# A change to a kernel

A Trainium2 kernel in raw Bass. Each change is traced through the code before it is run; then its result is given, and at the end why.

## The inputs

From the reference program:

~~~python
kernel_name = 'mk_flamingo_gated_d2_seqx_r8_3d45a7'
~~~

The reference program's inputs, by name, type and shape:

~~~text
x: float32 [8, 128, 512]
ctx_4096: float32 [8, 128, 512]
mask_1x1xSxS2_ff0: float32 [1, 1, 128, 128]
g_xattn: float32 [2]
g_ffn: float32 [2]
L0_ffn_W_base: float32 [512, 512]
L0_ffn_b_base: float32 [512]
L0_ffn_W_gate: float32 [8, 512]
L0_ffn_A: float32 [8, 16, 512]
L0_ffn_B: float32 [8, 512, 16]
L1_xattn_Wq: float32 [4096, 512]
L1_xattn_Wk: float32 [1024, 512]
L1_xattn_Wv: float32 [1024, 512]
L1_xattn_Wo: float32 [512, 4096]
L1_xattn_q_norm_w: float32 [128]
L1_xattn_k_norm_w: float32 [128]
L1_ffn_lora_A: float32 [8, 16, 512]
L1_ffn_lora_B: float32 [8, 512, 16]
L1_ffn_W: float32 [512, 512]
L1_ffn_bias: float32 [512]
L1_ffn_lora_weights: float32 [8]
~~~

## The kernel

This version passes the check below. Parts that the changes do not touch are left out, as marked.

~~~python
from contextlib import ExitStack
import concourse.bass as bass
from concourse import mybir
F32 = mybir.dt.float32
F32R = mybir.dt.float32r
ALU = mybir.AluOpType
ACT = mybir.ActivationFunctionType
AX = mybir.AxisListType
P = 128
B = 8
D = 512
CH = D // P
G = 8
HG = 4
E = 8
R = 16
ER = E * R
TOPK = 9
NEG = -(2.0 ** 127)
LN_EPS = 1e-5
RMS_EPS = 1e-5
(K_FWD, K_FWD_SW, V_ODD, V_ODD_SW, W_ODD, C_INV1, C_INV2,
 E_INV1, E_INV2, O_INV1, O_INV2, HOLD, IDENT) = range(13)
N_DFT = 13
def need(eng, sem, value, hold=False):
    if isinstance(value, int) and value <= 0:
        return
    eng.wait_ge(sem, value)
    if hold and not isinstance(value, int):
        eng.nop(nofuse=True)
def cols(start, n):
    return slice(start, start + n) if isinstance(start, int) else bass.ds(start, n)
def flamingo_kernel(nc, x, ctx_n, ctx_t, mask, gates, dft_d, wbase_d, wag_d, bb_d, bcat_d,
                    wq_d, wkv_d, wo_d, qn_d, kn_d, lA_d, lB_d, lw_d, w1_d, b1_d, out):
    with ExitStack() as top:
        def sem(name):
            return top.enter_context(nc.semaphore(name))
        def sb(stack, name, shape, dt=F32):
            return stack.enter_context(nc.sbuf_tensor(name, shape, dt))
        bank = [top.enter_context(nc.psum_tensor(f"bank{i}", [P, 512], F32)) for i in range(8)]
# ... lines 41 to 53 left out
def phase_a(nc, sem, sb, bank, xres, nT_hi, nT_lo, cT_hi, cT_lo, gate, ident, neghalf,
            x, ctx_n, ctx_t, gates, dft_d, wbase_d, wag_d, bb_d, bcat_d):
    with ExitStack() as st:
# ... lines 57 to 154 left out
        PICK = 5
        ROUTE = 7
        def xb(b):
            return xres[:, cols(b * D, D)]
        def looped(eng, slot):
            slot(0, True, False)
            slot(1, True, True)
            with eng.Fori(2, B) as b:
                slot(b, True, True)
            slot(B, False, True)
        with nc.Block() as block:
            @block.sync
            def _(sp):
                sp.dma_start(xb(0), x[0]).then_inc(ld_x[0], 16)
                sp.dma_start(ctxn[:, 0:D], ctx_n[0]).then_inc(ld_c[0], 16)
                sp.dma_start(dft[:], dft_d[:]).then_inc(ld_dft, 16)
                sp.dma_start(xres[:, D:].rearrange("p (b d) -> p b d", d=D),
                             x[1:].rearrange("b p d -> p b d")).then_inc(ld_x[1], 16)
                sp.dma_start(ctxn[:, D:].rearrange("p (b d) -> p b d", d=D),
                             ctx_n[1:].rearrange("b p d -> p b d")).then_inc(ld_c[1], 16)
                sp.dma_start(ctxt[:], ctx_t[:]).then_inc(ld_ct, 16)
            @block.gpsimd
            def _(pool):
                pool.memset(neghalf[:], -0.5).then_inc(consts, 1)
                pool.memset(ninth[:], NEG).then_inc(consts, 1)
                pool.memset(lg[:], NEG).then_inc(consts, 1)
                pool.memset(two[:], NEG).then_inc(consts, 1)
                pool.wait_ge(consts, 4)
                def inverse_root(stats, root, mv, rstd, n):
                    need(pool, stats, 2 * n + 2, hold=True)
                    pool.tensor_scalar(mv[:, 1:2], mv[:, 1:2], LN_EPS, None, ALU.add).then_inc(root, 1)
                    need(pool, root, 2 * n + 1)
                    pool.tensor_tensor(rstd[:], mv[:, 1:2], neghalf[:, 0:1], ALU.pow).then_inc(root, 1)
                def slot(b, f, h):
                    if h:
                        inverse_root(h_stats, h_root, h_mv, h_rstd, b - 1)
                        need(pool, h_norm, b)
                        pool.tensor_tensor(xb(b - 1), xb(b - 1), bb[:], ALU.add).then_inc(h_bias, 1)
                        inverse_root(g_stats, g_root, g_mv, g_rstd, b - 1)
                    if f:
                        need(pool, picked, PICK * b + PICK)
                        need(pool, w_trans, b)
                        pool.tensor_tensor(wlagn[:], wlag[:],
                                           wrec[:].unsqueeze(2).broadcast_to([P, CH, P]),
                                           ALU.mult).then_inc(w_norm, 1)
                        if isinstance(b, int) and b == 0:
                            pool.wait_ge(ld_ct, 16)
                        here = cols(b * P, P)
                        pool.tensor_copy(cT_hi[:, :, here], ctxt[:, :, here]).then_inc(ct_hi, 1)
                        need(pool, ct_hi, b + 1)
                        pool.tensor_tensor(cT_lo[:, :, here], ctxt[:, :, here], cT_hi[:, :, here].bitcast(F32),
                                           ALU.subtract).then_inc(ct_lo, 1)
                inverse_root(f_stats, f_root, f_mv, f_rstd, 0)
                need(pool, bias_gated, 1)
                def slot_pool(b, f, h):
                    slot(b, f, h)
                    if f and not (isinstance(b, int) and b >= B - 1):
                        inverse_root(f_stats, f_root, f_mv, f_rstd, b + 1)
                slot_pool(0, True, False)
                slot_pool(1, True, True)
                with pool.Fori(2, B - 1) as b:
                    slot_pool(b, True, True)
                slot_pool(B - 1, True, True)
                slot_pool(B, False, True)
            @block.scalar
            def _(act):
                act.dma_start(gates_in[:], gates[:]).then_inc(ld_g, 16)
                act.dma_start(wbase[:], wbase_d[:]).then_inc(ld_w[0], 16)
                act.dma_start(wag[:], wag_d[:]).then_inc(ld_w[1], 16)
                act.dma_start(bcat[:], bcat_d[:]).then_inc(ld_w[2], 16)
                act.dma_start(bb[:], bb_d[:]).then_inc(ld_w[3], 16)
                act.wait_ge(ld_g, 16)
                act.activation(gate[:], gates_in[:], ACT.Tanh).then_inc(tanhed, 1)
                def slot(b, f, h):
                    if f:
                        for i in range(4):
                            need(act, k_fwd, 4 * b + i + 1)
                            if i == 0:
                                need(act, o_prod, 4 * b)
                            act.activation(kf[:, i, :], bank[1 + i][:], ACT.Copy).then_inc(k_copied, 1)
                    if h:
                        need(act, h_trans, b)
                        act.activation(n1T[:].rearrange("p c t -> p (c t)"), bank[5][:],
                                       ACT.Copy).then_inc(h_copied, 1)
                    if f:
                        need(act, corr, b + 1)
                        need(act, picked, PICK * b + 3)
                        for j in range(CH):
                            act.activation(elag[:, j, :], bank[1][:, j * P:(j + 1) * P], ACT.Exp,
                                           bias=ntop[:, j:j + 1]).then_inc(e_lag, 1)
                    if h:
                        need(act, h_step, ROUTE * (b - 1) + 3)
                        act.activation(eg[:], lg[:, 0:E], ACT.Exp, bias=nlg[:]).then_inc(h_exp, 1)
                        need(act, hw_trans, b)
                        act.activation(hwT[:], bank[5][:, 0:P], ACT.Copy).then_inc(hw_copied, 1)
                    if f:
                        need(act, w_trans, b + 1)
                        act.activation(wT[:], bank[2][:], ACT.Copy).then_inc(w_copied, 1)
                    if h:
                        need(act, g_trans, b)
                        act.activation(nT_hi[:, :, cols((b - 1) * P, P)],
                                       bank[5][:].rearrange("p (c t) -> p c t", c=CH),
                                       ACT.Copy).then_inc(g_hi, 1)
                looped(act, slot)
            @block.tensor
# ... lines 260 to 330 left out
            def _(dve):
                dve.wait_ge(tanhed, 1)
                dve.wait_ge(ld_w[3], 16)
                dve.tensor_scalar(bb[:], bb[:], gate[:, 1:2], None, ALU.mult).then_inc(bias_gated, 1)
                def statistics(src, stat, mv, done, n):
                    dve.bn_stats(stat[:], src).then_inc(done, 1)
                    need(dve, done, 2 * n + 1, hold=True)
                    dve.bn_aggr(mv[:], stat[:]).then_inc(done, 1)
                def normalise(dst, src, mv, rstd, root, done, n):
                    need(dve, root, 2 * n + 2)
                    dve.tensor_scalar(dst[:], src, mv[:, 0:1], rstd[:], ALU.subtract, ALU.mult).then_inc(done, 1)
                def pick_lags(b):
                    need(dve, corr, b + 1, hold=True)
                    for j in range(CH):
                        t = dve.max(top8[:, j, :], bank[1][:, j * P:(j + 1) * P])
                    t.then_inc(picked, 1)
                    need(dve, picked, PICK * b + 1)
                    dve.tensor_scalar(ntop[:], top8[:, :, 0], -1.0, None, ALU.mult).then_inc(picked, 1)
                    for j in range(CH):
                        t = dve.match_replace(rest8[:, j, :], top8[:, j, :], bank[1][:, j * P:(j + 1) * P], NEG)
                    t.then_inc(picked, 1)
                    need(dve, picked, PICK * b + 3, hold=True)
                    for j in range(CH):
                        t = dve.max(next8[:, j, :], rest8[:, j, :])
                    t.then_inc(lag9, 1)
                    need(dve, lag9, 3 * b + 1)
                    dve.tensor_copy(ninth[:, :, 0], next8[:, :, 0]).then_inc(lag9, 1)
                    need(dve, lag9, 3 * b + 2, hold=True)
                    for j in range(CH):
                        t = dve.match_replace(rest9[:, j, :], ninth[:, j, :], rest8[:, j, :], NEG)
# ... lines 361 to 364 left out
                    for j in range(CH):
                        t = dve.scalar_tensor_tensor(wlag[:, j, :], rest9[:, j, :], NEG, elag[:, j, :],
                                                     ALU.is_equal, ALU.mult, accum_out=wsum[:, j:j + 1])
                    t.then_inc(picked, 1)
                    need(dve, picked, PICK * b + 4)
                    dve.reciprocal(wrec[:], wsum[:]).then_inc(picked, 1)
                def route(b):
                    n = ROUTE * b
                    need(dve, h_low, b + 1)
                    dve.tensor_copy(lg[:, 0:E], bank[7][:, ER:ER + E]).then_inc(h_step, 1)
                    need(dve, h_step, n + 1, hold=True)
                    dve.max(lg8[:], lg[:, 0:E]).then_inc(h_step, 1)
                    need(dve, h_step, n + 2)
                    dve.tensor_scalar(nlg[:], lg8[:, 0:1], -1.0, None, ALU.mult).then_inc(h_step, 1)
                    dve.tensor_copy(two[:, 0:2], lg8[:, 0:2]).then_inc(h_step, 1)
                    need(dve, h_step, n + 4, hold=True)
                    dve.match_replace(lgr[:], two[:], lg[:], NEG).then_inc(h_step, 1)
                    need(dve, h_step, n + 5)
                    need(dve, h_exp, b + 1)
                    dve.scalar_tensor_tensor(rw[:], lgr[:, 0:E], NEG, eg[:], ALU.is_equal, ALU.mult,
                                             accum_out=rsum[:]).then_inc(h_step, 1)
                    need(dve, h_step, n + 6)
                    dve.reciprocal(rrec[:], rsum[:]).then_inc(routed, 1)
                    need(dve, routed, 2 * b + 1)
                    dve.tensor_scalar(rwn[:], rw[:], rrec[:], None, ALU.mult).then_inc(routed, 1)
                    need(dve, routed, 2 * b + 2)
                    dve.tensor_tensor(hw[:].rearrange("p (e r) -> p e r", e=E),
                                      bank[7][:, 0:ER].rearrange("p (e r) -> p e r", e=E),
                                      rwn[:].unsqueeze(2).broadcast_to([P, E, R]), ALU.mult).then_inc(h_step, 1)
                def slot(b, f, h, more):
                    if f:
                        need(dve, q_fwd, b + 1)
                        need(dve, corr, b)
                        need(dve, k_copied, 4 * b + 1)
                        dve.tensor_tensor(prod1[:], bank[0][:], kf[:, 0, :], ALU.mult).then_inc(c_prod, 1)
                        need(dve, k_copied, 4 * b + 2)
                        dve.tensor_tensor(prod2[:], bank[0][:], kf[:, 1, :], ALU.mult).then_inc(c_prod, 1)
                    if f:
                        pick_lags(b)
                    if h:
                        route(b - 1)
                        need(dve, h_out, b)
                        need(dve, h_bias, b)
                        dve.scalar_tensor_tensor(xb(b - 1), bank[6][:], gate[:, 1:2], xb(b - 1),
                                                 ALU.mult, ALU.add).then_inc(h_added, 1)
                        need(dve, h_added, b, hold=True)
                        statistics(xb(b - 1), g_stat, g_mv, g_stats, b - 1)
                    if f:
                        need(dve, w_fwd, 2 * b + 1)
                        dve.tensor_tensor(op[:, 0, :], bank[3][:], kf[:, 0, :], ALU.mult).then_inc(o_prod, 1)
                        dve.tensor_tensor(op[:, 1, :], bank[3][:], kf[:, 1, :], ALU.mult).then_inc(o_prod, 1)
                        need(dve, w_fwd, 2 * b + 2)
                        dve.tensor_tensor(op[:, 2, :], bank[4][:], kf[:, 2, :], ALU.mult).then_inc(o_prod, 1)
                        dve.tensor_tensor(op[:, 3, :], bank[4][:], kf[:, 3, :], ALU.mult).then_inc(o_prod, 1)
                    if h:
                        need(dve, g_trans, b - 1)
                        normalise(n2, xb(b - 1), g_mv, g_rstd, g_root, g_norm, b - 1)
                    if more:
                        statistics(xb(b + 1), f_stat, f_mv, f_stats, b + 1)
                    if f:
                        need(dve, f_out, b + 1)
                        dve.scalar_tensor_tensor(xb(b), bank[0][:], gate[:, 0:1], xb(b),
                                                 ALU.mult, ALU.add).then_inc(f_added, 1)
                        need(dve, f_added, b + 1, hold=True)
                        statistics(xb(b), h_stat, h_mv, h_stats, b)
                    if more:
                        normalise(nx, xb(b + 1), f_mv, f_rstd, f_root, f_norm, b + 1)
                    if f:
                        normalise(n1, xb(b), h_mv, h_rstd, h_root, h_norm, b)
                    if h:
                        need(dve, g_trans, b)
                        need(dve, g_hi, b)
                        dve.tensor_tensor(nT_lo[:, :, cols((b - 1) * P, P)],
                                          bank[5][:].rearrange("p (c t) -> p c t", c=CH),
                                          nT_hi[:, :, cols((b - 1) * P, P)].bitcast(F32),
                                          ALU.subtract).then_inc(g_lo, 1)
                dve.wait_ge(consts, 4)
                dve.wait_ge(ld_dft, 16)
                dve.tensor_copy(ident[:], dft[:, IDENT, :]).then_inc(bias_gated, 1)
                dve.wait_ge(ld_x[0], 16)
                statistics(xb(0), f_stat, f_mv, f_stats, 0)
                normalise(nx, xb(0), f_mv, f_rstd, f_root, f_norm, 0)
                dve.wait_ge(ld_x[1], 16)
                slot(0, True, False, True)
                slot(1, True, True, True)
                with dve.Fori(2, B - 1) as b:
                    slot(b, True, True, True)
                slot(B - 1, True, True, False)
                slot(B, False, True, False)
def phase_c(nc, sem, sb, bank, xres, nT_hi, nT_lo, cT_hi, cT_lo, gate, ident, neghalf,
            mask, wq_d, wkv_d, wo_d, qn_d, kn_d):
    LAG = 4
    N = G * B
    with ExitStack() as st:
        qT_hi = sb(st, "qT_hi", [P, HG, B * P], F32R)
        qT_lo = sb(st, "qT_lo", [P, HG, B * P], F32R)
        kT_hi = sb(st, "kT_hi", [P, B * P], F32R)
        kT_lo = sb(st, "kT_lo", [P, B * P], F32R)
        v_hi = sb(st, "v_hi", [P, B * P], F32R)
        v_lo = sb(st, "v_lo", [P, B * P], F32R)
        wq_raw = sb(st, "wq_raw", [P, HG, CH * P])
        wq_hi = sb(st, "wq_hi", [P, HG, CH * P], F32R)
        wq_lo = sb(st, "wq_lo", [P, HG, CH * P], F32R)
        wo_raw = sb(st, "wo_raw", [P, HG, D])
        wo_hi = sb(st, "wo_hi", [P, HG, D], F32R)
        wo_lo = sb(st, "wo_lo", [P, HG, D], F32R)
        wkv_raw = sb(st, "wkv_raw", [P, CH * 2 * P])
        wkv_hi = sb(st, "wkv_hi", [P, CH * 2 * P], F32R)
        wkv_lo = sb(st, "wkv_lo", [P, CH * 2 * P], F32R)
        score = sb(st, "score", [P, HG, P])
        prob = sb(st, "prob", [P, HG, P])
        probn = sb(st, "probn", [P, HG, P])
        pT_hi = sb(st, "pT_hi", [P, HG * P], F32R)
        pT_lo = sb(st, "pT_lo", [P, HG * P], F32R)
        oT_hi = sb(st, "oT_hi", [P, HG * P], F32R)
# ... lines 480 to 485 left out
        norm_w = sb(st, "norm_w", [P, 2])
        wqk = sb(st, "wqk", [P, 1])
        qss = sb(st, "qss", [P, 4])
        rq = sb(st, "rq", [P, HG, B])
# ... lines 490 to 494 left out
        erec = sb(st, "erec", [P, HG])
        s_bank, q_bank, pt_bank, kv_bank, o_bank, y_bank, ss_bank, kt_bank = bank
        ld_mask = sem("c_mask_loaded")
        ld_norm = sem("c_norm_weights_loaded")
        ld_wq = [sem(f"c_wq_loaded{h}") for h in range(HG)]
        ld_wo = [sem(f"c_wo_loaded{h}") for h in range(HG)]
        ld_wkv = sem("c_wkv_loaded")
        ones_set = sem("c_ones_set")
        wqk_done = sem("c_wqk")
        wq_h = sem("c_wq_high")
        wq_l = sem("c_wq_low")
        wo_h = sem("c_wo_high")
        wo_l = sem("c_wo_low")
        wkv_h = sem("c_wkv_high")
        wkv_l = sem("c_wkv_low")
        s_done = sem("c_scores")
        q_done = sem("c_q")
        pt_done = sem("c_probs_turned")
        kv_done = sem("c_kv")
        y_done = sem("c_y")
        o_done = sem("c_o")
        kt_done = sem("c_k_turned")
        ss_done = sem("c_q_squares_summed")
        exped = sem("c_exp")
# ... lines 519 to 523 left out
        o_h = sem("c_o_high")
        k_h = sem("c_k_high")
        masked = sem("c_scores_masked")
        maxed = sem("c_max")
# ... lines 528 to 530 left out
        p_l = sem("c_p_low")
        k_nat = sem("c_k_normed")
        v_l = sem("c_v_low")
        y_add = sem("c_y_added")
        o_l = sem("c_o_low")
        k_l = sem("c_k_low")
        normed = sem("c_probs_normed")
        rq_done = sem("c_rq")
        k_eps = sem("c_k_eps")
        rk_done = sem("c_rk")
        def loops(eng, slot):
            for s in range(B - LAG, B):
                slot(-1, s)
            for s in range(B):
                slot(0, s)
            with eng.Fori(1, G - 1) as g:
                for s in range(B):
                    slot(g, s)
            for s in range(B):
                slot(G - 1, s)
            for s in range(2):
                slot(G, s)
        def on(g, s, ahead):
            return not isinstance(g, int) or 0 <= B * g + s + ahead < N
        def at(s, ahead, n=P, width=1):
            b = (s + ahead) % B
            return slice(b * P, (b + 1) * P)
        with nc.Block() as block:
            @block.sync
            def _(sp):
                def row(d, i):
                    return d[i] if isinstance(i, int) else d[bass.ds(i, 1)].rearrange("a p n -> p (a n)")
                sp.dma_start(wkv_raw[:], wkv_d[0]).then_inc(ld_wkv, 16)
                for h in range(HG):
                    sp.dma_start(wq_raw[:, h, :], wq_d[h]).then_inc(ld_wq[h], 16)
                sp.dma_start(norm_w[:, 0:1], qn_d[:]).then_inc(ld_norm, 16)
                sp.wait_ge(ld_norm, 16)
                sp.dma_start(norm_w[:, 1:2], kn_d[:]).then_inc(ld_norm, 16)
                sp.dma_start(maskt[:], mask[:]).then_inc(ld_mask, 16)
                for h in range(HG):
                    sp.dma_start(wo_raw[:, h, :], wo_d[h]).then_inc(ld_wo[h], 16)
                def refills(g):
                    need(sp, wkv_l, g + 1)
                    sp.dma_start(wkv_raw[:], row(wkv_d, g + 1)).then_inc(ld_wkv, 16)
                    for h in range(HG):
                        need(sp, wq_l, HG * g + h + 1)
                        sp.dma_start(wq_raw[:, h, :], row(wq_d, HG * (g + 1) + h)).then_inc(ld_wq[h], 16)
                    for h in range(HG):
                        need(sp, wo_l, HG * g + h + 1)
                        sp.dma_start(wo_raw[:, h, :], row(wo_d, HG * (g + 1) + h)).then_inc(ld_wo[h], 16)
                refills(0)
                with sp.Fori(1, G - 1) as g:
                    refills(g)
            @block.gpsimd
            def _(pool):
                pool.memset(ones[:], 1.0).then_inc(ones_set, 1)
                def split(raw, hi, lo, high, low, n):
                    pool.tensor_copy(hi, raw).then_inc(high, 1)
                    need(pool, high, n + 1)
                    pool.tensor_tensor(lo, raw, hi.bitcast(F32), ALU.subtract).then_inc(low, 1)
                def split_wq(g, h):
                    need(pool, ld_wq[h], 16 * g + 16)
                    need(pool, q_done, B * (g - 1) + HG + h + 1, hold=True)
                    split(wq_raw[:, h, :], wq_hi[:, h, :], wq_lo[:, h, :], wq_h, wq_l, HG * g + h)
                def split_wkv(g):
                    need(pool, ld_wkv, 16 * g + 16)
                    need(pool, kv_done, B * g, hold=True)
                    split(wkv_raw[:], wkv_hi[:], wkv_lo[:], wkv_h, wkv_l, g)
                def split_wo(g, h):
                    need(pool, ld_wo[h], 16 * g + 16)
                    need(pool, y_done, B * g, hold=True)
                    split(wo_raw[:, h, :], wo_hi[:, h, :], wo_lo[:, h, :], wo_h, wo_l, HG * g + h)
                split_wkv(0)
                for h in range(HG):
                    split_wq(0, h)
                wq_after = {2: (0,), 3: (1,), 4: (2,), 5: (3,)}
                wo_after = {1: (0, 1, 2), 2: (3,)}
                def slot(g, s):
                    n = B * g + s
                    filling = isinstance(g, int) and g < 0
                    following = not filling and on(g, 0, B)
                    if s == 4 and following:
                        split_wkv(g + 1)
                    if on(g, s, LAG):
                        need(pool, k_sq, n + LAG + 1, hold=True)
                        pool.tensor_scalar(kse[:], kss[:], P * RMS_EPS, None, ALU.add).then_inc(k_eps, 1)
                        need(pool, k_eps, n + LAG + 1)
                        need(pool, k_nat, n + LAG)
                        pool.tensor_tensor(rk[:], kse[:], neghalf[:, 0:1], ALU.pow).then_inc(rk_done, 1)
                    if on(g, s, 0):
                        need(pool, recip, n + 1)
                        need(pool, pt_done, n)
                        pool.tensor_tensor(probn[:], prob[:], erec[:].unsqueeze(2).broadcast_to([P, HG, P]),
                                           ALU.mult).then_inc(normed, 1)
                    if on(g, s, LAG):
                        need(pool, ss_out, n + LAG + 1)
                        first = 0 if s >= 4 else 4
                        pool.tensor_tensor(rq[:, s % HG, first:first + 4], qss[:], neghalf[:, 0:4],
                                           ALU.pow).then_inc(rq_done, 1)
                    if following:
                        for h in wq_after.get(s, ()):
                            split_wq(g + 1, h)
                    if not filling and on(g, 0, 0):
                        for h in wo_after.get(s, ()):
                            split_wo(g, h)
                loops(pool, slot)
            @block.scalar
            def _(act):
                def slot(g, s):
                    n = B * g + s
                    if on(g, s, 0):
                        need(act, maxed, n + 1)
                        need(act, normed, n)
                        for h in range(HG):
                            t = act.activation(prob[:, h, :], score[:, h, :], ACT.Exp, bias=nmax[:, h:h + 1],
                                               accum_out=esum[:, h:h + 1])
                        t.then_inc(exped, 1)
                    if on(g, s, LAG):
                        first = 0 if s >= 4 else 4
                        need(act, q_done, n + LAG + 1)
                        act.activation(qT_hi[:, s % HG, first * P:(first + 4) * P], q_bank[:],
                                       ACT.Copy).then_inc(q_h, 1)
                        need(act, ss_done, n + LAG)
                        act.activation(qsq[:], q_bank[:], ACT.Square).then_inc(q_sq, 1)
                    if on(g, s, -1):
                        need(act, pt_done, n)
                        act.activation(pT_hi[:], pt_bank[:], ACT.Copy).then_inc(p_h, 1)
                    if on(g, s, LAG):
                        need(act, kv_done, n + LAG + 1)
                        need(act, k_eps, n + LAG)
                        act.activation(ksq[:], kv_bank[:, 0:P], ACT.Square, accum_out=kss[:]).then_inc(k_sq, 1)
                        act.activation(v_hi[:, at(s, LAG)], kv_bank[:, P:2 * P], ACT.Copy).then_inc(v_h, 1)
                    if on(g, s, -1):
                        need(act, o_done, n)
                        need(act, y_done, n - 1)
                        act.activation(oT_hi[:], o_bank[:], ACT.Copy).then_inc(o_h, 1)
                    if on(g, s, LAG):
                        need(act, kt_done, n + LAG + 1)
                        act.activation(kT_hi[:, at(s, LAG)], kt_bank[:, 0:P], ACT.Copy,
                                       scale=wqk[:]).then_inc(k_h, 1)
                act.wait_ge(wqk_done, 2)
                loops(act, slot)
            @block.tensor
            def _(pe):
                pe.wait_ge(ones_set, 1)
                def three_pass(out, l_hi, l_lo, r_hi, r_lo, start, stop):
                    pe.matmul(out, l_hi, r_hi, start=start, stop=False)
                    pe.matmul(out, l_hi, r_lo, start=False, stop=False)
                    return pe.matmul(out, l_lo, r_hi, start=False, stop=stop)
                def scores(g, s):
                    n = B * g + s
                    need(pe, k_h, n + 1)
                    need(pe, k_l, n + 1)
                    if s % HG == 0:
                        need(pe, q_h, n + HG)
                        need(pe, q_l, n + HG)
                    need(pe, masked, n)
                    for h in range(HG):
                        t = three_pass(s_bank[:, h * P:(h + 1) * P],
                                       qT_hi[:, h, at(s, 0)], qT_lo[:, h, at(s, 0)],
                                       kT_hi[:, at(s, 0)], kT_lo[:, at(s, 0)], True, True)
                    t.then_inc(s_done, 1)
                def project_q(g, s):
                    n, h = B * g + s, s % HG
                    first = 0 if s >= 4 else 4
                    half = slice(first * P, (first + 4) * P)
                    if s >= 4:
                        need(pe, wq_l, HG * (g + 1) + h + 1)
                    need(pe, q_h, n + LAG)
                    need(pe, q_l, n + LAG)
                    need(pe, q_sq, n + LAG)
                    for c in range(CH):
                        w = slice(c * P, (c + 1) * P)
                        t = three_pass(q_bank[:], wq_hi[:, h, w], wq_lo[:, h, w],
                                       nT_hi[:, c, half], nT_lo[:, c, half], c == 0, c == CH - 1)
                    t.then_inc(q_done, 1)
                def turn_probs(g, s):
                    n = B * g + s
                    need(pe, normed, n)
                    need(pe, p_h, n - 1)
                    need(pe, p_l, n - 1)
                    for h in range(HG):
                        t = pe.transpose(pt_bank[:, h * P:(h + 1) * P], probn[:, h, :], ident[:])
                    t.then_inc(pt_done, 1)
                def project_kv(g, s):
                    n = B * g + s
                    if s == 4:
                        need(pe, wkv_l, g + 2)
                    need(pe, k_nat, n + LAG)
                    need(pe, v_h, n + LAG)
                    need(pe, v_l, n + LAG)
                    for c in range(CH):
                        w = slice(c * 2 * P, (c + 1) * 2 * P)
                        t = three_pass(kv_bank[:, 0:2 * P], cT_hi[:, c, at(s, LAG)], cT_lo[:, c, at(s, LAG)],
                                       wkv_hi[:, w], wkv_lo[:, w], c == 0, c == CH - 1)
                    t.then_inc(kv_done, 1)
                def project_out(g, s):
                    n = B * g + s
                    need(pe, o_h, n - 1)
                    need(pe, o_l, n - 1)
                    need(pe, y_add, n - 2)
                    for h in range(HG):
                        if s == 2:
                            need(pe, wo_l, HG * g + h + 1)
                        w = slice(h * P, (h + 1) * P)
                        t = three_pass(y_bank[:], oT_hi[:, w], oT_lo[:, w], wo_hi[:, h, :], wo_lo[:, h, :],
                                       h == 0, h == HG - 1)
                    t.then_inc(y_done, 1)
                def probs_v(g, s):
                    n = B * g + s
                    need(pe, p_h, n)
                    need(pe, p_l, n)
                    need(pe, o_h, n - 1)
                    need(pe, o_l, n - 1)
                    three_pass(o_bank[:], v_hi[:, at(s, -1)], v_lo[:, at(s, -1)], pT_hi[:], pT_lo[:],
                               True, True).then_inc(o_done, 1)
                def sum_squares(g, s):
                    n = B * g + s
                    need(pe, q_sq, n + LAG + 1)
                    need(pe, ss_out, n + LAG)
                    for j in range(4):
                        t = pe.matmul(ss_bank[:, j:j + 1], qsq[:, j * P:(j + 1) * P], ones[:],
                                      start=True, stop=True)
                    t.then_inc(ss_done, 1)
                def turn_k(g, s):
                    n = B * g + s
                    need(pe, k_nat, n + LAG + 1)
                    need(pe, k_h, n + LAG)
                    need(pe, k_l, n + LAG)
                    pe.transpose(kt_bank[:, 0:P], knat[:], ident[:]).then_inc(kt_done, 1)
                def slot(g, s):
                    if on(g, s, 0):
                        scores(g, s)
                    if on(g, s, -2) and s == 1:
                        project_out(g, s)
                    if on(g, s, LAG):
                        project_q(g, s)
                    if on(g, s, -1):
                        turn_probs(g, s)
                    if on(g, s, LAG):
                        project_kv(g, s)
                    if on(g, s, -2) and s not in (1, 2):
                        project_out(g, s)
                    if on(g, s, LAG):
                        sum_squares(g, s)
                    if on(g, s, -1):
                        probs_v(g, s)
                    if on(g, s, LAG):
                        turn_k(g, s)
                    if on(g, s, -2) and s == 2:
                        project_out(g, s)
                loops(pe, slot)
            @block.vector
            def _(dve):
                dve.wait_ge(ld_mask, 16)
                dve.wait_ge(ld_norm, 32)
                dve.tensor_scalar(wqk[:], norm_w[:, 0:1], float(P) ** 0.5, None, ALU.mult).then_inc(wqk_done, 1)
                dve.wait_ge(wqk_done, 1)
                dve.tensor_scalar(wqk[:], wqk[:], norm_w[:, 1:2], None, ALU.mult).then_inc(wqk_done, 1)
                dve.wait_ge(wqk_done, 2)
                def slot(g, s):
                    n = B * g + s
                    if on(g, s, 0):
                        need(dve, s_done, n + 1)
                        need(dve, exped, n)
                        if s % HG == 0:
                            need(dve, rq_done, n + HG)
                        for h in range(HG):
                            t = dve.scalar_tensor_tensor(score[:, h, :], s_bank[:, h * P:(h + 1) * P],
                                                         rq[:, h, s:s + 1], maskt[:], ALU.mult, ALU.add)
                        t.then_inc(masked, 1)
                        need(dve, masked, n + 1)
                        dve.tensor_reduce(nmax[:], score[:], AX.X, ALU.max, negate=True).then_inc(maxed, 1)
                    if on(g, s, LAG):
                        first = 0 if s >= 4 else 4
                        half = slice(first * P, (first + 4) * P)
                        need(dve, q_h, n + LAG + 1)
                        need(dve, q_sq, n + LAG + 1)
                        dve.tensor_tensor(qT_lo[:, s % HG, half], q_bank[:],
                                          qT_hi[:, s % HG, half].bitcast(F32), ALU.subtract).then_inc(q_l, 1)
                    if on(g, s, -1):
                        need(dve, p_h, n)
                        dve.tensor_tensor(pT_lo[:], pt_bank[:], pT_hi[:].bitcast(F32),
                                          ALU.subtract).then_inc(p_l, 1)
                    if on(g, s, 0):
                        need(dve, exped, n + 1)
                        need(dve, normed, n)
                        dve.reciprocal(erec[:], esum[:]).then_inc(recip, 1)
                    if on(g, s, LAG):
                        need(dve, rk_done, n + LAG + 1)
                        need(dve, kt_done, n + LAG)
                        need(dve, v_h, n + LAG + 1)
                        dve.tensor_scalar(knat[:], kv_bank[:, 0:P], rk[:], None, ALU.mult).then_inc(k_nat, 1)
                        dve.tensor_tensor(v_lo[:, at(s, LAG)], kv_bank[:, P:2 * P],
                                          v_hi[:, at(s, LAG)].bitcast(F32), ALU.subtract).then_inc(v_l, 1)
                    if on(g, s, -2) and s != 2:
                        add_out(g, s)
                    if on(g, s, LAG):
                        need(dve, ss_done, n + LAG + 1)
                        need(dve, rq_done, n + LAG)
                        dve.tensor_scalar(qss[:], ss_bank[:, 0:4], P * RMS_EPS, None, ALU.add).then_inc(ss_out, 1)
                    if on(g, s, -1):
                        need(dve, o_h, n)
                        dve.tensor_tensor(oT_lo[:], o_bank[:], oT_hi[:].bitcast(F32),
                                          ALU.subtract).then_inc(o_l, 1)
                    if on(g, s, LAG):
                        need(dve, k_h, n + LAG + 1)
                        dve.scalar_tensor_tensor(kT_lo[:, at(s, LAG)], kt_bank[:, 0:P], wqk[:],
                                                 kT_hi[:, at(s, LAG)].bitcast(F32),
                                                 ALU.mult, ALU.subtract).then_inc(k_l, 1)
                    if on(g, s, -2) and s == 2:
                        add_out(g, s)
                def add_out(g, s):
                    n = B * g + s
                    b = (s - 2) % B
                    xb = xres[:, b * D:(b + 1) * D]
                    need(dve, y_done, n - 1)
                    need(dve, y_add, n - 2)
                    dve.scalar_tensor_tensor(xb, y_bank[:], gate[:, 2:3], xb, ALU.mult, ALU.add).then_inc(y_add, 1)
                loops(dve, slot)
def phase_d(nc, sem, sb, bank, xres, gate, ident, neghalf, lA_d, lB_d, lw_d, w1_d, b1_d, out):
    with ExitStack() as st:
        lA = sb(st, "lA", [P, D])
        lB = sb(st, "lB", [P, D])
        lw = sb(st, "lw", [P, 1])
        w1 = sb(st, "w1", [P, CH, D])
        b1 = sb(st, "b1", [P, D])
        coef = sb(st, "coef", [P, 1])
        lBc = sb(st, "lBc", [P, D])
        weff = sb(st, "weff", [P, CH, D])
        we_hi = sb(st, "we_hi", [P, CH, D], F32R)
# ... lines 862 to 886 left out
        W_BANKS, T_BANKS, Y_BANKS = bank[0:4], bank[4:6], bank[6:8]
        def xb(b):
            return xres[:, b * D:(b + 1) * D]
        with nc.Block() as block:
            @block.sync
            def _(sp):
                for t, d, s_ in ((lA, lA_d, ld[0]), (lB, lB_d, ld[1]), (lw, lw_d, ld[2]), (w1, w1_d, ld[3]),
                                 (b1, b1_d, ld[4])):
                    sp.dma_start(t[:], d[:]).then_inc(s_, 16)
                for b in range(B):
                    sp.wait_ge(ysum, b + 1)
                    if b >= 2:
                        sp.wait_ge(stored[b % 2], 16 * (b // 2))
                    sp.dma_start(out[b], y[:, b % 2, :]).then_inc(stored[b % 2], 16)
                for i in range(2):
                    sp.wait_ge(stored[i], 16 * B // 2)
            @block.gpsimd
            def _(pool):
                for b in range(B):
                    i = b % 2
                    pool.wait_ge(stats, 2 * b + 2)
                    pool.tensor_scalar(mv[:, i, 1:2], mv[:, i, 1:2], LN_EPS, None, ALU.add).then_inc(root, 1)
                    pool.wait_ge(root, 2 * b + 1)
                    pool.tensor_tensor(rstd[:, i:i + 1], mv[:, i, 1:2], neghalf[:, 0:1],
                                       ALU.pow).then_inc(root, 1)
                    pool.wait_ge(coefd, 3)
                    pool.wait_ge(norm, b + 1)
                    pool.tensor_tensor(xb(b), xb(b), bg[:], ALU.add).then_inc(bias, 1)
            @block.scalar
            def _(act):
                for c in range(CH):
                    act.wait_ge(we_sum, c + 1)
                    act.activation(we_hi[:, c, :], weff[:, c, :], ACT.Copy).then_inc(we_h, 1)
                for b in range(B):
                    i = b % 2
                    act.wait_ge(turned, b + 1)
                    if b >= 2:
                        act.wait_ge(mm, b - 1)
                    act.activation(tT_hi[:, i, :], T_BANKS[i][:], ACT.Copy).then_inc(t_h, 1)
            @block.tensor
            def _(pe):
                pe.wait_ge(coefd, 2)
                pe.wait_ge(ld[0], 16)
                for c in range(CH):
                    pe.matmul(W_BANKS[c][:], lA[:, c * P:(c + 1) * P], lBc[:],
                              start=True, stop=True).then_inc(folded, 1)
                def turn(b):
                    pe.wait_ge(norm, b + 1)
                    if b >= 2:
                        pe.wait_ge(t_l, b - 1)
                    for c in range(CH):
                        t = pe.transpose(T_BANKS[b % 2][:, c * P:(c + 1) * P], n3[:, b % 2, c * P:(c + 1) * P],
                                         ident[:])
                    t.then_inc(turned, 1)
                turn(0)
                pe.wait_ge(we_l, CH)
                for b in range(B):
                    if b + 1 < B:
                        turn(b + 1)
                    i = b % 2
                    pe.wait_ge(t_h, b + 1)
                    pe.wait_ge(t_l, b + 1)
                    if b >= 2:
                        pe.wait_ge(ysum, b - 1)
                    for c in range(CH):
                        w = slice(c * P, (c + 1) * P)
                        pe.matmul(Y_BANKS[i][:], tT_hi[:, i, w], we_hi[:, c, :], start=(c == 0), stop=False)
                        pe.matmul(Y_BANKS[i][:], tT_hi[:, i, w], we_lo[:, c, :], start=False, stop=False)
                        t = pe.matmul(Y_BANKS[i][:], tT_lo[:, i, w], we_hi[:, c, :],
                                      start=False, stop=(c == CH - 1))
                    t.then_inc(mm, 1)
            @block.vector
            def _(dve):
                def layer_norm(b):
                    i = b % 2
                    dve.bn_stats(stat[:, i, :], xb(b)).then_inc(stats, 1)
                    dve.wait_ge(stats, 2 * b + 1)
                    dve.bn_aggr(mv[:, i, :], stat[:, i, :]).then_inc(stats, 1)
                def normalise(b):
                    i = b % 2
                    dve.wait_ge(root, 2 * b + 2)
                    if b >= 2:
                        dve.wait_ge(turned, b - 1)
                    dve.tensor_scalar(n3[:, i, :], xb(b), mv[:, i, 0:1], rstd[:, i:i + 1],
                                      ALU.subtract, ALU.mult).then_inc(norm, 1)
                layer_norm(0)
                for i in (1, 2, 4):
                    dve.wait_ge(ld[i], 16)
                dve.tensor_scalar(coef[:], lw[:], 2.0, None, ALU.mult).then_inc(coefd, 1)
                dve.wait_ge(coefd, 1)
                dve.tensor_scalar(lBc[:], lB[:], coef[:], None, ALU.mult).then_inc(coefd, 1)
                dve.tensor_scalar(bg[:], b1[:], gate[:, 3:4], None, ALU.mult).then_inc(coefd, 1)
                normalise(0)
                layer_norm(1)
                dve.wait_ge(ld[3], 16)
                for c in range(CH):
                    dve.wait_ge(folded, c + 1)
                    dve.tensor_tensor(weff[:, c, :], W_BANKS[c][:], w1[:, c, :], ALU.add).then_inc(we_sum, 1)
                for c in range(CH):
                    dve.wait_ge(we_h, c + 1)
                    dve.tensor_tensor(we_lo[:, c, :], weff[:, c, :], we_hi[:, c, :].bitcast(F32),
                                      ALU.subtract).then_inc(we_l, 1)
                def low_part(b):
                    dve.wait_ge(t_h, b + 1)
                    dve.tensor_tensor(tT_lo[:, b % 2, :], T_BANKS[b % 2][:], tT_hi[:, b % 2, :].bitcast(F32),
                                      ALU.subtract).then_inc(t_l, 1)
                low_part(0)
                for b in range(B):
                    if b + 1 < B:
                        normalise(b + 1)
                    if b + 2 < B:
                        layer_norm(b + 2)
                    if b + 1 < B:
                        low_part(b + 1)
                    dve.wait_ge(mm, b + 1)
                    dve.wait_ge(bias, b + 1)
                    if b >= 2:
                        dve.wait_ge(stored[b % 2], 16 * (b // 2))
                    dve.scalar_tensor_tensor(y[:, b % 2, :], Y_BANKS[b % 2][:], gate[:, 3:4], xb(b),
                                             ALU.mult, ALU.add).then_inc(ysum, 1)
def dft_constants():
    import numpy as np
# ... lines 1009 to 1024 left out
    def less_last_row(m):
        m = m.copy()
        m[:, P - 1] -= m.sum(1)
        return m
    hold = np.zeros((P, P))
# ... lines 1030 to 1033 left out
def kernel(**inputs):
# ... lines 1035 to 1038 left out
    def chunked(w):
        return w.reshape(w.shape[0], CH, P).transpose(2, 1, 0)
# ... lines 1041 to 1066 left out
    for name, v in laid.items():
        v = np.ascontiguousarray(v)
        arrays[f"in_{name}"] = v
        args.append(nc.dram_tensor(f"in_{name}", v.shape, mybir.dt.from_np(v.dtype), kind="ExternalInput").ap())
    args.append(nc.dram_tensor("out_0", (B, P, D), F32, kind="ExternalOutput").ap())
# ... lines 1072 to 1079 left out
~~~

## The check

Each version is built for the chip and then run in the instruction-level simulator with its race detector on. The run must end, and the outputs must be finite and agree with the reference within bounds. A version can fail by a data race, a semaphore race, a deadlock, NaN or inf, wrong values, a read of memory that it has not written, or a refusal by the build. The simulator fills memory that was never written with NaN and refuses most reads of bytes that still belong to an earlier tile.

## Change 1, to the kernel above

~~~diff
--- before.py
+++ after.py
@@ -455,6 +455,8 @@
             mask, wq_d, wkv_d, wo_d, qn_d, kn_d):
     LAG = 4
     N = G * B
+    WQ_SLOT = {2: (0,), 3: (1,), 4: (2,), 5: (3,)}
+    WO_SLOT = {1: (0, 1, 2), 2: (3,)}
     with ExitStack() as st:
         qT_hi = sb(st, "qT_hi", [P, HG, B * P], F32R)
         qT_lo = sb(st, "qT_lo", [P, HG, B * P], F32R)
@@ -584,33 +586,27 @@
             @block.gpsimd
             def _(pool):
                 pool.memset(ones[:], 1.0).then_inc(ones_set, 1)
-                def split(raw, hi, lo, high, low, n):
-                    pool.tensor_copy(hi, raw).then_inc(high, 1)
-                    need(pool, high, n + 1)
-                    pool.tensor_tensor(lo, raw, hi.bitcast(F32), ALU.subtract).then_inc(low, 1)
-                def split_wq(g, h):
-                    need(pool, ld_wq[h], 16 * g + 16)
-                    need(pool, q_done, B * (g - 1) + HG + h + 1, hold=True)
-                    split(wq_raw[:, h, :], wq_hi[:, h, :], wq_lo[:, h, :], wq_h, wq_l, HG * g + h)
-                def split_wkv(g):
-                    need(pool, ld_wkv, 16 * g + 16)
-                    need(pool, kv_done, B * g, hold=True)
-                    split(wkv_raw[:], wkv_hi[:], wkv_lo[:], wkv_h, wkv_l, g)
-                def split_wo(g, h):
-                    need(pool, ld_wo[h], 16 * g + 16)
-                    need(pool, y_done, B * g, hold=True)
-                    split(wo_raw[:, h, :], wo_hi[:, h, :], wo_lo[:, h, :], wo_h, wo_l, HG * g + h)
-                split_wkv(0)
+                def low_wq(g, h):
+                    need(pool, wq_h, HG * g + h + 1)
+                    pool.tensor_tensor(wq_lo[:, h, :], wq_raw[:, h, :], wq_hi[:, h, :].bitcast(F32),
+                                       ALU.subtract).then_inc(wq_l, 1)
+                def low_wkv(g):
+                    need(pool, wkv_h, g + 1)
+                    pool.tensor_tensor(wkv_lo[:], wkv_raw[:], wkv_hi[:].bitcast(F32),
+                                       ALU.subtract).then_inc(wkv_l, 1)
+                def low_wo(g, h):
+                    need(pool, wo_h, HG * g + h + 1)
+                    pool.tensor_tensor(wo_lo[:, h, :], wo_raw[:, h, :], wo_hi[:, h, :].bitcast(F32),
+                                       ALU.subtract).then_inc(wo_l, 1)
+                low_wkv(0)
                 for h in range(HG):
-                    split_wq(0, h)
-                wq_after = {2: (0,), 3: (1,), 4: (2,), 5: (3,)}
-                wo_after = {1: (0, 1, 2), 2: (3,)}
+                    low_wq(0, h)
                 def slot(g, s):
                     n = B * g + s
                     filling = isinstance(g, int) and g < 0
                     following = not filling and on(g, 0, B)
                     if s == 4 and following:
-                        split_wkv(g + 1)
+                        low_wkv(g + 1)
                     if on(g, s, LAG):
                         need(pool, k_sq, n + LAG + 1, hold=True)
                         pool.tensor_scalar(kse[:], kss[:], P * RMS_EPS, None, ALU.add).then_inc(k_eps, 1)
@@ -628,16 +624,35 @@
                         pool.tensor_tensor(rq[:, s % HG, first:first + 4], qss[:], neghalf[:, 0:4],
                                            ALU.pow).then_inc(rq_done, 1)
                     if following:
-                        for h in wq_after.get(s, ()):
-                            split_wq(g + 1, h)
+                        for h in WQ_SLOT.get(s, ()):
+                            low_wq(g + 1, h)
                     if not filling and on(g, 0, 0):
-                        for h in wo_after.get(s, ()):
-                            split_wo(g, h)
+                        for h in WO_SLOT.get(s, ()):
+                            low_wo(g, h)
                 loops(pool, slot)
             @block.scalar
             def _(act):
+                def high_wq(g, h):
+                    need(act, ld_wq[h], 16 * g + 16)
+                    need(act, q_done, B * (g - 1) + HG + h + 1)
+                    act.activation(wq_hi[:, h, :], wq_raw[:, h, :], ACT.Copy).then_inc(wq_h, 1)
+                def high_wkv(g):
+                    need(act, ld_wkv, 16 * g + 16)
+                    need(act, kv_done, B * g)
+                    act.activation(wkv_hi[:], wkv_raw[:], ACT.Copy).then_inc(wkv_h, 1)
+                def high_wo(g, h):
+                    need(act, ld_wo[h], 16 * g + 16)
+                    need(act, y_done, B * g)
+                    act.activation(wo_hi[:, h, :], wo_raw[:, h, :], ACT.Copy).then_inc(wo_h, 1)
+                high_wkv(0)
+                for h in range(HG):
+                    high_wq(0, h)
                 def slot(g, s):
                     n = B * g + s
+                    filling = isinstance(g, int) and g < 0
+                    following = not filling and on(g, 0, B)
+                    if s == 4 and following:
+                        high_wkv(g + 1)
                     if on(g, s, 0):
                         need(act, maxed, n + 1)
                         need(act, normed, n)
@@ -652,6 +667,10 @@
                                        ACT.Copy).then_inc(q_h, 1)
                         need(act, ss_done, n + LAG)
                         act.activation(qsq[:], q_bank[:], ACT.Square).then_inc(q_sq, 1)
+                    if on(g, s, LAG - 1):
+                        need(act, kt_done, n + LAG)
+                        act.activation(kT_hi[:, at(s, LAG - 1)], kt_bank[:, 0:P], ACT.Copy,
+                                       scale=wqk[:]).then_inc(k_h, 1)
                     if on(g, s, -1):
                         need(act, pt_done, n)
                         act.activation(pT_hi[:], pt_bank[:], ACT.Copy).then_inc(p_h, 1)
@@ -664,10 +683,12 @@
                         need(act, o_done, n)
                         need(act, y_done, n - 1)
                         act.activation(oT_hi[:], o_bank[:], ACT.Copy).then_inc(o_h, 1)
-                    if on(g, s, LAG):
-                        need(act, kt_done, n + LAG + 1)
-                        act.activation(kT_hi[:, at(s, LAG)], kt_bank[:, 0:P], ACT.Copy,
-                                       scale=wqk[:]).then_inc(k_h, 1)
+                    if following:
+                        for h in WQ_SLOT.get(s, ()):
+                            high_wq(g + 1, h)
+                    if not filling and on(g, 0, 0):
+                        for h in WO_SLOT.get(s, ()):
+                            high_wo(g, h)
                 act.wait_ge(wqk_done, 2)
                 loops(act, slot)
             @block.tensor
@@ -754,17 +775,19 @@
                     t.then_inc(ss_done, 1)
                 def turn_k(g, s):
                     n = B * g + s
-                    need(pe, k_nat, n + LAG + 1)
-                    need(pe, k_h, n + LAG)
-                    need(pe, k_l, n + LAG)
+                    need(pe, k_nat, n + LAG)
+                    need(pe, k_h, n + LAG - 1)
+                    need(pe, k_l, n + LAG - 1)
                     pe.transpose(kt_bank[:, 0:P], knat[:], ident[:]).then_inc(kt_done, 1)
                 def slot(g, s):
                     if on(g, s, 0):
                         scores(g, s)
+                    if on(g, s, LAG):
+                        project_q(g, s)
+                    if on(g, s, LAG - 1):
+                        turn_k(g, s)
                     if on(g, s, -2) and s == 1:
                         project_out(g, s)
-                    if on(g, s, LAG):
-                        project_q(g, s)
                     if on(g, s, -1):
                         turn_probs(g, s)
                     if on(g, s, LAG):
@@ -775,8 +798,6 @@
                         sum_squares(g, s)
                     if on(g, s, -1):
                         probs_v(g, s)
-                    if on(g, s, LAG):
-                        turn_k(g, s)
                     if on(g, s, -2) and s == 2:
                         project_out(g, s)
                 loops(pe, slot)
@@ -808,6 +829,11 @@
                         need(dve, q_sq, n + LAG + 1)
                         dve.tensor_tensor(qT_lo[:, s % HG, half], q_bank[:],
                                           qT_hi[:, s % HG, half].bitcast(F32), ALU.subtract).then_inc(q_l, 1)
+                    if on(g, s, LAG - 1):
+                        need(dve, k_h, n + LAG)
+                        dve.scalar_tensor_tensor(kT_lo[:, at(s, LAG - 1)], kt_bank[:, 0:P], wqk[:],
+                                                 kT_hi[:, at(s, LAG - 1)].bitcast(F32),
+                                                 ALU.mult, ALU.subtract).then_inc(k_l, 1)
                     if on(g, s, -1):
                         need(dve, p_h, n)
                         dve.tensor_tensor(pT_lo[:], pt_bank[:], pT_hi[:].bitcast(F32),
@@ -833,11 +859,6 @@
                         need(dve, o_h, n)
                         dve.tensor_tensor(oT_lo[:], o_bank[:], oT_hi[:].bitcast(F32),
                                           ALU.subtract).then_inc(o_l, 1)
-                    if on(g, s, LAG):
-                        need(dve, k_h, n + LAG + 1)
-                        dve.scalar_tensor_tensor(kT_lo[:, at(s, LAG)], kt_bank[:, 0:P], wqk[:],
-                                                 kT_hi[:, at(s, LAG)].bitcast(F32),
-                                                 ALU.mult, ALU.subtract).then_inc(k_l, 1)
                     if on(g, s, -2) and s == 2:
                         add_out(g, s)
                 def add_out(g, s):
~~~

### Trace

1. Hunks in order.
 - `WQ_SLOT` and `WO_SLOT` replace `wq_after` and `wo_after`, with the same contents.
 - GpSimd: `split_*` becomes `low_*`. Pool now only subtracts into `wq_lo`, `wkv_lo`, `wo_lo`, and waits on `wq_h`, `wkv_h`, `wo_h`. The load waits and `q_done`, `kv_done`, `y_done` waits leave Pool.
 - Scalar: `high_*` writes `wq_hi`, `wkv_hi`, `wo_hi` and increments the `_h` semaphores. `high_wkv` is at the head of slot 4; `high_wq` and `high_wo` are at the slot's end.
 - Scalar: the `kT_hi` copy moves to `LAG - 1`, after `qsq`.
 - PE: `turn_k` moves to `LAG - 1` with each wait lowered by one. `project_q` moves ahead of it and of `project_out` at s=1.
 - Vector: `kT_lo` moves to `LAG - 1`, after `qT_lo`.

2. Counts of `turn_k`. `on(g, s, LAG - 1)` holds for n = -3 to 60, which is 64 trips. At n=-3 it waits `k_nat` >= 1, which the vector slot n=-4 gives. At n=10 it waits `k_nat` >= 14, and slot 9 gives 9+5 = 14. At n=60 it waits for 64, and slot 59 gives 64. Each trip raises `kt_done` to n+4, the value that ACT waits for with `need(act, kt_done, n + LAG)`. Closed.

3. Can `knat` be overwritten before it is turned? The vector write in slot n waits `need(dve, kt_done, n + LAG)`. That count now comes from `turn_k` in the same slot n. PE issues it before `project_kv`, and it needs only `k_nat` n+4 and `k_h`, `k_l` n+3, all from the slot before. The write is ordered and no cycle arises. `kt_bank` is rewritten only after `k_h` and `k_l` reach n+3, so both readers have finished.

4. Do scores see their K in time? At n=0 `scores` needs `k_h` >= 1 and `k_l` >= 1. Slots -3 to -1 supply up to 3. A middle trip n=20 needs 21, and slot 19 has given 23. Closed.

5. Is the weight split ordered across ACT and Pool? Pool's `low_wkv` reads `wkv_raw` with only `wkv_h` as its wait. ACT's increment comes after its waits on `ld_wkv` and `kv_done`, so the load and the old PE reads are behind it. The refill waits `wkv_l`, which implies both reads of the raw tile. The same chain serves `wq` and `wo`. ACT writes SBUF from SBUF, and Pool subtracts SBUF from SBUF, both legal. Closed for races.

6. `high_wkv(g + 1)` at s=4 waits `kv_done` >= 8(g+1). `project_kv` in slot n raises it to n+5, so slot 8g+3 gives 8g+8. `project_kv(g, 4)` waits `wkv_l` g+2, and ACT issues `high_wkv` before anything else in slot 4. No cycle there.

7. `high_wq(g + 1, h)` at s = h+2 waits `q_done` >= 8g+h+5. Slot 8g+h gives exactly that. Its consumer is `project_q` at s = 4+h, two slots later. For g=0, h=0: ACT's end of slot 2 against PE's slot 4. By itself this has room, provided ACT reaches the end of slot 2.

8. `high_wo` at s=1: heads 0, 1, 2 for g=0 wait `y_done` >= 0, which is skipped. For g=1 they wait `y_done` >= 8. `project_out` in slot n raises the count to n-1, so n=9 gives 8, and PE issues it at s=1 without a new `wo` wait. ACT in slot 9 itself waits `y_done` n-1 = 8 for `oT_hi`. That also closes.

9. `high_wo` at s=2, head 3: is the end of ACT's slot reachable before its consumer must run? Take g=0, s=2, n=2.
 - ACT reaches `if on(g, s, -1):` (item 1, true), then `need(act, o_done, n)` and `need(act, y_done, n - 1)`, that is `y_done` >= 1, before it writes `oT_hi`.
 - `y_done` is incremented only in `project_out`. Slot 1 has `on(0, 1, -2)` = (-1 >= 0), false. So the first increment is `project_out(0, 2)`, and the count is 0 until it finishes.
 - `project_out(0, 2)` has s == 2, so for h=3 it waits `need(pe, wo_l, HG * g + h + 1)`, `wo_l` >= 4.
 - Heads 0, 1, 2 are lowered in Pool slot 1, giving 3. The fourth increment is `low_wo(0, 3)` in Pool slot 2, which first waits `wo_h` >= 4.
 - `wo_h` reaches 4 only by `high_wo(0, 3)`, which ACT issues at the end of slot 2, behind the wait for `y_done` >= 1.
 The chain is ACT `y_done` -> PE `wo_l` -> Pool `wo_h` -> ACT.

10. Could ACT pass its wait and issue the later activation first? The Trainium skill's PSUM page says that the ScalarE queue is strict FIFO, so `high_wo(0, 3)` cannot move ahead of the blocked `oT_hi` copy. Could PE raise `y_done` without the last head? `t.then_inc(y_done, 1)` stands after the loop over four heads, on head 3's last matmul. In the old order Pool made `wo_hi` itself after waiting only on the load and `y_done` >= 8g, so the ACT leg of the cycle did not exist. The cycle is real.

11. Does Pool also block before `low_wo(0, 3)`? It calls `low_wq(1, 0)` first, which waits `wq_h` >= 5 from ACT's end of slot 2, behind the same blocked wait. This is a second leg into the same stop.

12. Could anything fail sooner, in slots -4 to 1? `kT_hi` positions are first reused for item 8, written at n=5, after the stop. PE's `project_q` ahead of `project_out` touches `q_bank` under `q_h`, `q_l`, `q_sq` n+4. The initial `high_wq(0, h)` waits are at most 0 on `q_done`, and the loads do not depend on ACT. No race or unwritten read shows before slot 2. The lines left out of phase C declare buffers and semaphores and do not alter these waits.

13. Weighing: the races and counts around `turn_k` and the split close. The circular wait at g=0, s=2 holds on every schedule, because each leg has one producer and each queue keeps its order there. The forecast is that the run stops in phase C, slot 2, with ACT, PE and Pool waiting on one another.

Verdict before the run: it deadlocks (chance of passing: 2 in 100).

### Result

The version deadlocked.

~~~text
DeadlockException: Deadlock detected!
simulate(): machine quiescent with 17 timeline(s) still parked — deadlock:
  Core 0: ACT waits for PE, PE waits for PL, PL waits for ACT.
  The program has branches, so an instruction said to be still to come may never run.
  Core 0: ACT is stuck at I-1586 (Activation, kernel.py:685): c_y (Sem177) is 0 and must be >= 1. PE I-2460 (Matmult, kernel.py:700) would add 1, but comes 2 instru
~~~

## Trying a fix

Step 9 names this loop, step 11 its second leg: `c_y` is `y_done`, 0 against the `n - 1` = 1 of ACT's `oT_hi` wait at n=2. Both `high_wo(0, 3)` and `high_wq(1, 0)` must precede that wait. Moving both loops keeps the split on ACT. The message is cut.

~~~diff
--- before.py
+++ after.py
@@ -680,8 +680,4 @@
                         act.activation(ksq[:], kv_bank[:, 0:P], ACT.Square, accum_out=kss[:]).then_inc(k_sq, 1)
                         act.activation(v_hi[:, at(s, LAG)], kv_bank[:, P:2 * P], ACT.Copy).then_inc(v_h, 1)
-                    if on(g, s, -1):
-                        need(act, o_done, n)
-                        need(act, y_done, n - 1)
-                        act.activation(oT_hi[:], o_bank[:], ACT.Copy).then_inc(o_h, 1)
                     if following:
                         for h in WQ_SLOT.get(s, ()):
@@ -690,4 +686,8 @@
                         for h in WO_SLOT.get(s, ()):
                             high_wo(g, h)
+                    if on(g, s, -1):
+                        need(act, o_done, n)
+                        need(act, y_done, n - 1)
+                        act.activation(oT_hi[:], o_bank[:], ACT.Copy).then_inc(o_h, 1)
                 act.wait_ge(wqk_done, 2)
                 loops(act, slot)
~~~

At s=2 `high_wq` needs `q_done` 8g+5, given in slot 8g, and `high_wo` needs `y_done` 8g, given in slot 8g+1. Both now precede the `oT_hi` wait, so Pool can raise `wo_l` and PE can finish `project_out`. At s=1, g>=1, `project_out` needs only earlier slots' values, so the moved wait makes no new cycle. Counts and buffers are unchanged. The remaining risk is a later race that the early stop hid. Chance of passing: 90 in 100.

The patched version passed the check.

The run confirms that the patch cures the fault in the simulator; it was not run on a chip. ACT still makes the high parts of the weights and Pool the low parts, so "keeps the split on ACT" is true of the high parts only. What it gives up is that the `oT_hi` copy now queues behind the weight copies of slots 1 to 5. "must precede" holds for `high_wq(1, 0)` only while Pool calls `low_wq(1, 0)` before `low_wo(0, 3)`: with Pool's two weight loops swapped as well, moving the `WO_SLOT` loop alone would break the cycle. No run tested the two moves apart.

## Why change 1 failed

The deciding rule is the code's wait values plus program order on each engine: work that a blocked wait depends on may not stand behind that wait in the same queue. The PSUM skill page says that the ScalarE and GpSimdE queues are strict FIFO and that matmuls start in program order, so a chip would be expected to hang too (not run). In the earlier passing kernel Pool made `wo_hi` itself, so nothing led back to work behind ACT's blocked wait.

The trace in hindsight. Steps 9 to 11 decided it, and they hold. Step 12's statement about the left-out lines of phase C is a guess, though the verdict does not rest on it. Step 1 places `high_wq` and `high_wo` at the end of ACT's slot; in the patched version they come earlier, and the counts given in steps 7 and 8 stay the same. Its pass supports, in the simulator, steps 2 to 8 on the moved `turn_k` and the split across two engines. It settles nothing about those on a chip.

To carry over. When work moves from one engine's queue to another's, list every wait ahead of it in the new queue and check, in every kind of trip where it can block, that none needs a result which itself waits, directly or through other engines, for the moved work.
